# A change to a kernel

A Trainium2 kernel in raw Bass. Each change is traced through the code before it is run; then its result is given, and at the end why.

## The inputs

From the reference program:

~~~python
kernel_name = 'mk_xattn_ffn_d1_seqx_r8_05dd63'
~~~

The reference program's inputs, by name, type and shape:

~~~text
x: float32 [4, 256, 128]
ctx_1024: float32 [4, 256, 128]
mask_BxS2_bf1: bool [4, 256]
L0_xattn_g_x: float32 [128]
L0_xattn_b_x: float32 [128]
L0_xattn_g_l: float32 [128]
L0_xattn_b_l: float32 [128]
L0_xattn_Wq: float32 [128, 1024]
L0_xattn_Wkv: float32 [128, 2048]
L0_xattn_Wout: float32 [1024, 128]
L0_xattn_g_o: float32 [128]
L0_xattn_b_o: float32 [128]
L0_ffn_centroids: float32 [64, 128]
L0_ffn_expert_biases: float32 [64]
L0_ffn_Ws_up: float32 [128, 64]
L0_ffn_Ws_down: float32 [64, 128]
L0_ffn_W_up: float32 [64, 128, 64]
L0_ffn_W_down: float32 [64, 64, 128]
~~~

## The kernel

This version passes the check below. Parts that the changes do not touch are left out, as marked.

~~~python
import math
from contextlib import ExitStack
import concourse.bass as bass
from concourse import mybir
F32 = mybir.dt.float32
F32R = mybir.dt.float32r
F16 = mybir.dt.float16
U8 = mybir.dt.uint8
I32 = mybir.dt.int32
ALU = mybir.AluOpType
ACT = mybir.ActivationFunctionType
AX_X = mybir.AxisListType.X
P = 128
# ... lines 14 to 20 left out
def xattn_moe(nc, x, ctx_in, mask, g_x, b_x, g_l, b_l, wq, wkv, wout, g_o, b_o,
              centroids, expert_biases, ws_up, ws_down, w_up, w_down, out):
    B, S, D = x.shape
    T = B * S
    NT = T // P
    KEYS = 2 * S
    KT = KEYS // P
    QT = S // P
    DH = 64
    INNER = wq.shape[1]
    PAIRS = INNER // (2 * DH)
    SCALE = DH ** -0.5
    E, _, FF = w_up.shape
    FT = E * FF // P
    TILES = 2 * QT
    LEAD = 6
    assert D == P and TILES == 4 and KEYS == 512 and NT == 8 and LEAD % 2 == 0
    stack = ExitStack()
    with stack:
        def sem(name):
            return stack.enter_context(nc.semaphore(name))
# ... lines 42 to 51 left out
        (ident, one16, ident16, zeros16, cols, stats, mv, rs, shift, tmp, pick16, ones, range_v, neg_max, p_bias, ln_range, p_sum, p_rinv,
         ), top = lay(base, [
            ("ident", [P, P], F32), ("one16", [P, P], F16), ("ident16", [P, P], F16), ("zeros16", [P, 512], F16),
# ... lines 55 to 57 left out
            ("neg_max", [P, TILES], F32), ("p_bias", [P, TILES], F32), ("ln_range", [P, 1], F32), ("p_sum", [P, 2, TILES], F32),
            ("p_rinv", [P, 2, TILES], F32),
        ])
        step_base = top
        (tok, x_in, kvT, wqT, wkT), end1 = lay(step_base, [
            ("tok", [P, B, KT, P], F32), ("x_in", [P, NT, P], F32), ("kvT", [P, B, KEYS], F32),
            ("wqT", [P, PAIRS, P], F32), ("wkT", [P, PAIRS, 2, P], F32),
        ])
        (sc, prob, p16, pT, rinv_sb, ao), end2 = lay(step_base, [
            ("sc", [P, TILES, KEYS], F32), ("prob", [P, TILES, KEYS], F32),
            ("p16", [P, TILES, 2, KEYS], F16),
            ("pT", [P, 2, 2, 2 * KT, QT, P], F16), ("rinv_sb", [P, S], F32), ("ao", [P, S], F32),
        ])
        v_base = max(end1, end2)
        (v16, w_all, kv_hi, kv_lo, q_hi, q_lo, mask_add, wo_s), raw_base = lay(v_base, [
            ("v16", [P, B * KT, 2, INNER], F16),
            ("w_all", [P, PAIRS, 4, P], F32R),
            ("kv_hi", [P, B, KEYS], F32R), ("kv_lo", [P, B, KEYS], F32R),
            ("q_hi", [P, 2, T], F32R), ("q_lo", [P, 2, T], F32R),
            ("mask_add", [P, B, KEYS], F32), ("wo_s", [P, PAIRS, P], F32),
        ])
        v_end = v_base + B * KT * INNER * 4
# ... lines 80 to 83 left out
        (wq_s, wkv_s, wv_hi, wv_lo, mask_u8), end1 = lay(raw_base, [
            ("wq_s", [P, INNER], F32), ("wkv_s", [P, 2 * INNER], F32),
            ("wv_hi", [P, INNER], F32R), ("wv_lo", [P, INNER], F32R),
            ("mask_u8", [P, B, S], U8),
# ... lines 88 to 91 left out
        (x_res, go_row, bo_row, bias_row, cent, centT, wsu, wsd, wsd_hi, wsd_lo, w_sum, top8, x1,
         ), h_base = lay(v_base, [
# ... lines 94 to 96 left out
            ("w_sum", [P, 2, NT], F32), ("top8", [P, NT, 8], F32), ("x1", [P, NT, P], F32),
# ... lines 98 to 107 left out
        LAST = FT - LEAD
# ... lines 109 to 112 left out
            ("xh", [P, NT, P], F32), ("xfT", [P, T], F32), ("hs", [FF, T], F32),
            ("biased", [P, NT, E], F32), ("left", [P, NT, E], F32),
            ("gate", [P, NT, E], F32), ("combine", [P, NT, E], F32), ("cw16", [P, NT, 2, E], F16),
        ])
        assert SCRATCH <= FT - LEAD and end3 <= raw_base
        (sel16, h_hi, h_lo, cwT16, wd_hi, wd_lo, wu_hi, wu_lo, wsu_hi, wsu_lo, xf_hi, xf_lo), end3 = lay(step_base, [
            ("sel16", [P, E, FF], F16), ("h_hi", [P, 2, T], F32R), ("h_lo", [P, 2, T], F32R),
            ("cwT16", [P, T], F16), ("wd_hi", [P, 2, P], F32R), ("wd_lo", [P, 2, P], F32R),
            ("wu_hi", [P, 2, P], F32R), ("wu_lo", [P, 2, P], F32R),
            ("wsu_hi", [P, FF], F32R), ("wsu_lo", [P, FF], F32R),
            ("xf_hi", [P, T], F32R), ("xf_lo", [P, T], F32R),
# ... lines 124 to 131 stand in the diff
            return (0, 1)[n % 2] if n < 8 else (0, 1, 6, 7)[n % 4]
        def v_before(n):
# ... lines 134 to 142 stand in the diff
        spread_at = {3 * n: CLOSING + 2 + n for n in range(FT - 3 - CLOSING)}
        spread_at[3 * len(spread_at) + 2] = FT - 1
        closing = []
        for n, item in enumerate(halves):
            if n in spread_at:
                closing.append(("spread", spread_at[n], 0))
            closing.append(item)
        closing_low = []
        for what, tile, half in closing:
            if what == "spread":
                closing_low.append(("weigh", tile))
            elif what == "down" and half == 0:
                if tile + 1 < LAST:
                    closing_low.append(("low", tile + 1))
                if LAST <= tile + 2 < FT:
                    closing_low.append(("low", tile + 2))
        s_x = [sem("s_x0"), sem("s_x1")]
        s_ctx = [sem("s_ctx0"), sem("s_ctx1")]
        s_cols, s_mask = sem("s_cols"), sem("s_mask")
        s_wq, s_wk, s_wv, s_wo = sem("s_wq"), sem("s_wk"), sem("s_wv"), sem("s_wo")
# ... lines 163 to 169 stand in the diff
        s_var, s_std = sem("s_var"), sem("s_std")
        s_tok, s_tokc = sem("s_tok"), sem("s_tokc")
        s_shift, s_shift2 = sem("s_shift"), sem("s_shift2")
        s_tp, s_kvtp = sem("s_tp"), sem("s_kvtp")
        s_wT = sem("s_wT")
        s_kvT, s_kvhi, s_kvlo = sem("s_kvT"), sem("s_kvhi"), sem("s_kvlo")
        s_m, s_mhi, s_mlo = sem("s_m"), sem("s_mhi"), sem("s_mlo")
        s_wvhi, s_wvlo = sem("s_wvhi"), sem("s_wvlo")
        s_v, s_vhi, s_vlo = sem("s_v"), sem("s_vhi"), sem("s_vlo")
        s_maskadd = sem("s_maskadd")
# ... lines 180 to 186 stand in the diff
        s_outT, s_outTt, s_d2 = sem("s_outT"), sem("s_outTt"), sem("s_d2")
        s_var2, s_std2 = sem("s_var2"), sem("s_std2")
        s_biased = sem("s_biased")
        s_xh, s_xhT, s_xfT, s_xfhi, s_xflo = (sem("s_xh"), sem("s_xhT"), sem("s_xfT"), sem("s_xfhi"),
                                              sem("s_xflo"))
        s_cent, s_centT, s_aff, s_sigmoid = sem("s_cent"), sem("s_centT"), sem("s_aff"), sem("s_sigmoid")
        s_xres = sem("s_xres")
        s_cw, s_cwt, s_cwT, s_sel = sem("s_cw"), sem("s_cwt"), sem("s_cwT"), sem("s_sel")
        s_pick = sem("s_pick")
        s_sw, s_su, s_ssilu, s_shi, s_slo, s_sd = (sem("s_sw"), sem("s_su"), sem("s_ssilu"),
                                                   sem("s_shi"), sem("s_slo"), sem("s_sd"))
        s_wu, s_wd, s_pchain = sem("s_wu"), sem("s_wd"), sem("s_pchain")
# ... lines 199 to 210 left out
        def _(sp):
            def load_tokens(half):
                two = slice(2 * half, 2 * half + 2)
                sp.dma_start(x_in[:, QT * 2 * half:QT * 2 * (half + 1), :],
                             x[two, :, :].rearrange("b (q p) d -> p (b q) d", p=P)).then_inc(s_x[half], 16)
                for b in (2 * half, 2 * half + 1):
                    sp.dma_start(tok[:, b, 0:QT, :],
                                 ctx_in[b, :, :].rearrange("(q p) d -> p q d", p=P)).then_inc(s_ctx[half], 16)
            load_tokens(0)
            load_tokens(1)
            for i, v in enumerate((g_x, b_x, g_l, b_l)):
                sp.dma_start(cols[:, i:i + 1], col(v)).then_inc(s_cols, 16)
            sp.dma_start(wo_s[:, :, :], wout.rearrange("(r p) d -> p r d", p=P)).then_inc(s_wo, 16)
            sp.dma_start(mask_u8[:, :, :],
                         mask.rearrange("(o b) s -> o b s", o=1).broadcast_to([P, B, S])).then_inc(s_mask, 16)
            def load_experts(part):
                sp.dma_start(wup_s[:, bass.ds(part * (E // PAIRS), E // PAIRS), :],
                             w_up[bass.ds(part * (E // PAIRS), E // PAIRS), :, :].rearrange("e d f -> d e f"))\
                    .then_inc(s_wup, 16)
                sp.dma_start(wdn_s[:, bass.ds(part * (FT // PAIRS), FT // PAIRS), :],
# ... lines 231 to 243 stand in the diff
                        sp.wait_ge(s_maskadd, 1)
                        sp.wait_ge(s_vlo, CHUNKS)
                    load_experts(i // B)
            sp.wait_ge(s_av, STEPS - 2)
            sp.dma_start(x_res[:, :, :], x.rearrange("b (q p) d -> p (b q) d", p=P)).then_inc(s_late, 16)
            sp.dma_start(go_row[:, :], row(g_o).broadcast_to([P, P])).then_inc(s_late, 16)
            sp.dma_start(bo_row[:, :], row(b_o).broadcast_to([P, P])).then_inc(s_late, 16)
            sp.dma_start(bias_row[:, :], row(expert_biases).broadcast_to([P, E])).then_inc(s_late, 16)
            sp.dma_start(cent[:, :], centroids).then_inc(s_late, 16)
            sp.dma_start(wsu[:, :], ws_up).then_inc(s_late, 16)
            sp.dma_start(wsd[:, :], ws_down).then_inc(s_late, 16)
            for half in range(2):
                sp.wait_ge(s_y, half + 1)
                sp.dma_start(out.rearrange("b (q p) d -> p (b q) d", p=P)[:, 4 * half:4 * half + 4, :],
                             y_out[:, 4 * half:4 * half + 4, :]).then_inc(s_out, 16)
            sp.wait_ge(s_out, 32)
        LATE = 16 * 7
        @block.gpsimd
        def _(pool):
            pool.memset(ident[:, :], 0.0).then_inc(s_pool, 1)
# ... lines 264 to 271 left out
            for m, fill in ((ident, 1.0), (one16, 1.0), (ident16, 1.0 / RANGE16)):
# ... lines 273 to 276 left out
                pool.affine_select(out=pick16[:, :], in_=pick16[:, :], compare_op=ALU.not_equal,
                                   fill=1.0 / RANGE16, base=-part * E, pattern=[[-1, E]],
                                   channel_multiplier=1).then_inc(s_pick, 1)
                pool.wait_ge(s_pick, part + 2)
            pool.wait_ge(s_wvhi, 1)
            pool.tensor_tensor(wv_lo[:, :], wkv_s[:, INNER:2 * INNER], wv_hi[:, :].bitcast(F32),
                               ALU.subtract).then_inc(s_wvlo, 1)
            for b in range(B // 2, B):
                pool.wait_ge(s_kvhi, b + 1)
                pool.tensor_tensor(kv_lo[:, b, :], kvT[:, b, :], kv_hi[:, b, :].bitcast(F32), ALU.subtract)\
                    .then_inc(s_kvlo, 1)
# ... lines 288 to 311 stand in the diff
            pool.wait_ge(s_wout, PAIRS * B + 1)
            pool.tensor_copy(wsu_hi[:, :], wsu[:, :]).then_inc(s_sw, 1)
            pool.tensor_copy(wsd_hi[:, :], wsd[:, :]).then_inc(s_sw, 1)
            pool.wait_ge(s_sw, 2)
            pool.tensor_tensor(wsu_lo[:, :], wsu[:, :], wsu_hi[:, :].bitcast(F32), ALU.subtract).then_inc(s_sw, 1)
# ... lines 317 to 323 stand in the diff
                pool.tensor_tensor(lo, w[:, bass.ds(f * P, P)], hi.bitcast(F32), ALU.subtract)\
                    .then_inc(done, 1)
# ... lines 326 to 345 stand in the diff
            for f in range(2):
                split_up(f + LEAD, f % 2, LEAD + 2 * f)
                split_down(f, f % 2, LEAD + 2 * f + 1, guard=False)
            with pool.Fori(1, (FT - LEAD) // 2) as i:
                for u in range(2):
                    split_up(i * 2 + (u + LEAD), u, i * 4 + (LEAD + 2 * u))
                    split_down(i * 2 + u, u, i * 4 + (LEAD + 2 * u + 1))
            for f in range(LAST, FT):
                pool.tensor_copy(last_wd_hi[:, f - LAST, :], wdn_s[:, f, :]).then_inc(s_pchain, 1)
                pool.wait_ge(s_pchain, FT + f + 1)
                pool.tensor_tensor(last_wd_lo[:, f - LAST, :], wdn_s[:, f, :],
                                   last_wd_hi[:, f - LAST, :].bitcast(F32), ALU.subtract).then_inc(s_wd, 1)
        @block.scalar
        def _(act):
# ... lines 360 to 366 left out
            def evac_wk(g):
                act.wait_ge(s_tp, g + 1)
                for head in range(2):
                    cut = slice(head * DH, (head + 1) * DH)
                    act.activation(wkT[cut, 4 * g:4 * g + 4, head, :],
                                   ps[cut, SCORE_BANK + g, :].rearrange("p (r c) -> p r c", r=4),
                                   ACT.Copy).then_inc(s_wT, 1)
            def evac_wq(g):
                act.wait_ge(s_tp, g + 3)
                act.activation(wqT[:, 4 * g:4 * g + 4, :],
                               ps[:, SCORE_BANK + 2 + g, :].rearrange("p (r c) -> p r c", r=4),
                               ACT.Copy).then_inc(s_wT, 1)
            def normalise_context(b):
                if b % 2 == 0:
                    act.wait_ge(s_shift, b // 2 + 1)
                for q in range(QT):
                    j = b // 2 * NT + 4 + b % 2 * QT + q
# ... lines 384 to 386 left out
            def m_high(g):
                act.wait_ge(s_m, g + 1)
                act.activation(w_all[:, 2 * g:2 * g + 2, 0:2, :],
                               ps[:, SCORE_BANK + g, :].rearrange("p (r k c) -> p r k c", r=2, k=2),
                               ACT.Copy).then_inc(s_mhi, 1)
            def evac_tokens(b):
                act.wait_ge(s_kvtp, b + 1)
                for part in range(2):
                    act.activation(kvT[:, b, part * S:(part + 1) * S],
                                   ps[:, AV_BANK + b % 2, part * S:(part + 1) * S], ACT.Identity,
# ... lines 397 to 399 left out
            act.activation(tmp[:, 1, 0:1], ident[:, 0:1], ACT.Sqrt).then_inc(s_table, 1)
# ... lines 401 to 406 left out
            act.activation(wv_hi[:, :], wkv_s[:, INNER:2 * INNER], ACT.Copy).then_inc(s_wvhi, 1)
            act.activation(squares[:, :], wkv_s[:, INNER:2 * INNER], ACT.Square,
                           accum_out=range_v[:, 0:1]).then_inc(s_squares, 1)
            normalise_context(0)
            normalise_context(1)
            act.wait_ge(s_cols, 64)
            act.wait_ge(s_squares, 1)
            act.activation(squares[:, 0:4], cols[:, :], ACT.Square, accum_out=range_v[:, 1:2]).then_inc(s_squares, 1)
            evac_tokens(0)
            root(1)
            evac_tokens(1)
            m_high(0)
            normalise_context(2)
# ... lines 420 to 427 stand in the diff
                               scale=-1.0, accum_out=p_sum[:, i % 2, t:t + 1]).then_inc(s_exp, 1)
            def shift_range(i, t):
                act.wait_ge(s_masked, i * TILES + t + 2)
                if i:
# ... lines 432 to 442 stand in the diff
                act.activation(q_hi[:, head, half * 512:(half + 1) * 512], ps[:, bank, :],
                               ACT.Copy).then_inc(s_qhi, 1)
            for what, n in OPENING:
                if what == "v":
                    if n == 0:
                        act.wait_ge(s_range, 3)
                    act.wait_ge(s_v, n + 1)
                    act.activation(v16[:, n // 2, 0, n % 2 * 512:(n % 2 + 1) * 512], ps[:, v_bank(n), :], ACT.Copy,
                                   scale=range_v[:, 6:7]).then_inc(s_vhi, 1)
                elif what == "m":
                    m_high(n)
                elif what == "t":
# ... lines 455 to 462 stand in the diff
                    exp(0, n)
            def evac_out(half):
                act.wait_ge(s_wout, PAIRS * B - 1 + 2 * half)
                act.activation(outT[:, half * 512:(half + 1) * 512], ps[:, OUT_BANK + half, :], ACT.Copy)\
                    .then_inc(s_outT, 1)
            def root2(n, last):
                act.wait_ge(s_var2, last + 1)
                cut = slice(4 * n, 4 * last + 4)
                act.activation(rs[:, cut], tmp[:, 0, cut], ACT.Sqrt).then_inc(s_std2, 1)
            for i in range(1, STEPS):
                shift_range(i, 0)
                if 2 <= i <= STEPS - B + 1:
# ... lines 475 to 485 stand in the diff
            evac_out(1)
            root2(1, 2)
            def fill_selector(half):
                cut = slice(half * E // 2, (half + 1) * E // 2)
                act.activation(sel16[:, cut, :], pick16[:, cut].unsqueeze(2).broadcast_to([P, E // 2, FF]),
                               ACT.Copy).then_inc(s_sel, 1)
            act.wait_ge(s_pick, 3)
            fill_selector(0)
            def evac_xf(half):
                act.wait_ge(s_xhT, half + 1)
                act.activation(xfT[:, half * 512:(half + 1) * 512], ps[:, 4 + half, :], ACT.Copy)\
                    .then_inc(s_xfT, 1)
            def xf_high(half):
                act.wait_ge(s_xfT, half + 1)
                act.activation(xf_hi[:, half * 512:(half + 1) * 512], xfT[:, half * 512:(half + 1) * 512],
                               ACT.Copy).then_inc(s_xfhi, 1)
            act.wait_ge(s_shift2, 1)
            for j in range(4):
                ins = act.activation(xh[:, j, :], x1[:, j, :], ACT.Identity, bias=shift[:, j:j + 1],
# ... lines 505 to 519 left out
            def shared_high():
                act.wait_ge(s_ssilu, 1)
                act.activation(h_hi[0:FF, 1, :], hs[:, :], ACT.Copy).then_inc(s_shi, 1)
# ... lines 523 to 526 left out
            def h_high(f, u, guard=True):
# ... lines 528 to 530 left out
                act.activation(h_hi[:, u, :], h_all[:, bass.ds(f * T, T)], ACT.Copy).then_inc(s_hhi, 1)
# ... lines 532 to 551 left out
            for f in range(LAST, FT):
# ... lines 553 to 555 left out
                act.activation(last_hi[:, f - LAST, :], h[:, f, :], ACT.Copy).then_inc(s_hhi, 1)
# ... lines 557 to 559 left out
            act.activation(yT[:, 512:1024], ps[:, Y_BANK + 1, :], ACT.Copy).then_inc(s_yT[1], 1)
        @block.tensor
        def _(pe):
# ... lines 563 to 568 left out
            for g, (w, loaded) in enumerate(((wkv_s, s_wk), (wkv_s, s_wk), (wq_s, s_wq), (wq_s, s_wq))):
                pe.wait_ge(loaded, 16)
                for j in range(4):
                    r = 4 * (g % 2) + j
                    mm = pe.transpose(ps[:, SCORE_BANK + g, j * P:(j + 1) * P], w[:, r * P:(r + 1) * P],
                                      ident[:, :])
                mm.then_inc(s_tp, 1)
            def transpose_tokens(b):
                pe.wait_ge(s_tok, b + 1)
                pe.wait_ge(s_tokc, QT * (b + 1))
                if b >= 2:
                    pe.wait_ge(s_kvT, 2 * (b - 1))
                for j in range(KT):
                    mm = pe.transpose(ps[:, AV_BANK + b % 2, j * P:(j + 1) * P], tok[:, b, j, :],
                                      ident[:, :])
                mm.then_inc(s_kvtp, 1)
            pe.wait_ge(s_wT, 6)
            def head_matrices(g):
                for j in range(2):
                    r = 2 * g + j
                    mm = pe.matmul(ps[:, SCORE_BANK + g, j * 256:(j + 1) * 256], wqT[:, r, :],
                                   wkT[:, r, :, :], start=True, stop=True)
                mm.then_inc(s_m, 1)
# ... lines 592 to 597 left out
            def queries(pair, quarter, bank=Q_BANK):
                head, half = quarter % 2, quarter // 2
                rows = slice(2 * half, 2 * half + 2)
                three(ps[:, bank, :].rearrange("p (b s) -> p b s", b=2),
                      w_all[:, pair, head, :], w_all[:, pair, 2 + head, :],
                      kv_hi[:, rows, S:2 * S], kv_lo[:, rows, S:2 * S]).then_inc(s_q, 1)
            def scores(i, t):
                b = i % B
                head, qt = t // QT, t % QT
                at = b * S + qt * P
                three(ps[:, SCORE_BANK + (i * TILES + t) % SCORE_BANKS, :], q_hi[:, head, at:at + P], q_lo[:, head, at:at + P],
                      kv_hi[:, b, :], kv_lo[:, b, :]).then_inc(s_score, 1)
            pe.wait_ge(s_squares, 2)
            pe.matmul(ps[:, OUT_BANK, 0:2], ones[:, :], range_v[:, 0:2], start=True, stop=True).then_inc(s_range, 1)
            pe.wait_ge(s_wvlo, 1)
            pe.wait_ge(s_range, 2)
            for what, n in OPENING:
                if what == "v":
                    b, j, half = n // (2 * KT), n // 2 % KT, n % 2
                    if n % (2 * KT) == 0:
# ... lines 618 to 623 left out
                elif what == "t":
                    transpose_tokens(n)
                elif what == "q":
                    if n == 0:
                        pe.wait_ge(s_kvlo, B)
                        pe.wait_ge(s_mlo, PAIRS // 2)
                    if n >= 2:
                        pe.wait_ge(s_qlo, n - 1)
                    queries(0, n, SCORE_BANK + 2 + n % 2)
                elif what == "s":
                    if n == 0:
                        pe.wait_ge(s_qlo, 4)
                    if n >= SCORE_BANKS:
                        pe.wait_ge(s_masked, n + 1 - SCORE_BANKS)
# ... lines 638 to 645 stand in the diff
                for n, (j, v, p) in enumerate(terms):
                    for head in range(2):
                        cut = slice(head * DH, (head + 1) * DH)
                        mm = pe.matmul(ps[cut, AV_BANK, 0:S],
                                       v16[:, b * KT + j, v, pair * P + head * DH:pair * P + (head + 1) * DH],
                                       pT[:, i % 2, head, p * KT + j, :, :].rearrange("p q c -> p (q c)"),
                                       start=(n == 0), stop=(n == len(terms) - 1), skip_group_check=True)
# ... lines 653 to 667 stand in the diff
                pe.matmul(ps[:, OUT_BANK + at // 512, at % 512:at % 512 + S], wo_s[:, pair, :], ao[:, :],
                          start=False, stop=False, skip_group_check=True).then_inc(s_wout, 1)
            def turn_out(half, bank):
                pe.wait_ge(s_outT, half + 1)
                for j in range(4):
                    at = (4 * half + j) * P
                    mm = pe.transpose(ps[:, bank, j * P:(j + 1) * P], outT[:, at:at + P], ident[:, :])
                mm.then_inc(s_outTt, 1)
            pe.wait_ge(s_vlo, CHUNKS)
            pe.wait_ge(s_woscaled, 1)
            for n in range(2):
                mm = pe.matmul(ps[:, OUT_BANK + n, :], zeros16[:, 0:P], zeros16[:, :], start=True, stop=True)
            mm.then_inc(s_wout, 1)
            def score_step(i, t):
                if t == 0 and i % B == 0:
                    pe.wait_ge(s_qlo, i + 2)
                if t == 0 and i % B == 2:
                    pe.wait_ge(s_qlo, i + 2)
                pe.wait_ge(s_masked, i * TILES + t + 1 - SCORE_BANKS)
                scores(i, t)
            for i in range(1, STEPS + 2):
# ... lines 689 to 708 stand in the diff
                    mm = pe.transpose(ps[:, 4 + half, j * P:(j + 1) * P], xh[:, 4 * half + j, :], ident[:, :])
                mm.then_inc(s_xhT, 1)
            def affinities(half):
                if half == 0:
                    pe.wait_ge(s_centT, 1)
                pe.wait_ge(s_xfT, half + 1)
                for j in range(4):
                    at = (4 * half + j) * P
                    mm = pe.matmul(ps[:, 6 + half, j * E:(j + 1) * E], xfT[:, at:at + P], centT[:, :],
                                   start=True, stop=True)
                mm.then_inc(s_aff, 1)
# ... lines 720 to 723 left out
            def up_half(u, half, hi=wu_hi, lo=wu_lo):
                cut = slice(half * 512, (half + 1) * 512)
                return three(ps[:, U_BANK + 2 * u + half, :], hi[:, u, :], lo[:, u, :],
                             xf_hi[:, cut], xf_lo[:, cut])
            def up(f, u, hi=wu_hi, lo=wu_lo):
                pe.wait_ge(s_wu, f + 1)
                up_half(u, 0, hi, lo)
                up_half(u, 1, hi, lo).then_inc(s_u, 1)
# ... lines 732 to 737 left out
            pe.wait_ge(s_wu, 2)
# ... lines 739 to 745 left out
            def spread(f, guard=True):
# ... lines 747 to 749 left out
                for half in range(2):
                    mm = pe.matmul(ps[:, CW_BANK + half, :], w, cwT16[:, half * 512:(half + 1) * 512],
                                   start=True, stop=True)
                mm.then_inc(s_cwb, 1)
            def down_half(half, w_hi, w_lo, h_hi, h_lo):
                return three(ps[:, Y_BANK + half, :], w_hi, w_lo, h_hi, h_lo, start=False, stop=False)
            def down(f, u):
                pe.wait_ge(s_hlo, f + 1)
                pe.wait_ge(s_wd, f + 1)
                for half in range(2):
                    cut = slice(half * 512, (half + 1) * 512)
                    mm = down_half(half, wd_hi[:, u, :], wd_lo[:, u, :], h_hi[:, u, cut], h_lo[:, u, cut])
                mm.then_inc(s_down, 1)
            for f in range(2, LEAD):
                if f == LEAD - 2:
# ... lines 765 to 767 left out
                    for j in range(NT):
                        mm = pe.transpose(t16[:, j * P:(j + 1) * P],
                                          cw16[:, j, :, :].rearrange("p a e -> p (a e)"), one16[:, :])
                    mm.then_inc(s_cwt, 1)
# ... lines 772 to 776 left out
                if f < 4:
                    up(f, f % 2, wd_hi, wd_lo)
# ... lines 779 to 782 left out
            for half in range(2):
# ... lines 784 to 787 left out
                mm = pe.matmul(o, wsd_lo[:, :], h_hi[0:FF, 1, cut], start=False, stop=False,
                               skip_group_check=True)
            mm.then_inc(s_sd, 1)
# ... lines 791 to 797 left out
            for what, f, half in closing:
                cut = slice(half * 512, (half + 1) * 512)
                if what == "spread":
                    spread(f)
                elif what == "up":
                    if half == 0:
                        pe.wait_ge(s_silu, f - 1)
                        pe.wait_ge(s_wu, f + 1)
                    mm = up_half(f % 2, half)
                    if half == 1:
                        mm.then_inc(s_u, 1)
                else:
                    if half == 0:
                        pe.wait_ge(s_hlo, f + 1)
                        pe.wait_ge(s_wd, f + 1)
                    if f < LAST:
                        mm = down_half(half, wd_hi[:, f % 2, :], wd_lo[:, f % 2, :],
                                       h_hi[:, f % 2, cut], h_lo[:, f % 2, cut])
                    else:
                        mm = down_half(half, last_wd_hi[:, f - LAST, :], last_wd_lo[:, f - LAST, :],
                                       last_hi[:, f - LAST, cut], last_lo[:, f - LAST, cut])
                    if f < LAST and half == 1:
                        mm.then_inc(s_down, 1)
                    if f == FT - 1:
                        mm.then_inc(s_last, 1)
            for g in range(2):
                pe.wait_ge(s_yT[g], 1)
                for j in range(4):
                    mm = pe.transpose(ps[:, 2 + g, j * P:(j + 1) * P],
                                      yT[:, (4 * g + j) * P:(4 * g + j + 1) * P], ident[:, :])
                mm.then_inc(s_yt, 1)
        @block.vector
        def _(dve):
# ... lines 831 to 836 left out
            chain(dve.memset(mask_add[:, :, S:KEYS], 0.0))
            def inverse_std(w, done, at=0):
                r, v, t = rs[:, at:at + w], tmp[:, 0, at:at + w], tmp[:, 1, at:at + w]
                dve.wait_ge(*done)
# ... lines 841 to 857 left out
            def normalise(o, tile, j):
                return dve.tensor_scalar(o, tile, mv[:, j, 0:1], rs[:, j:j + 1], ALU.subtract, ALU.mult)
# ... lines 860 to 862 left out
            def spread_of(half):
                at = half * NT
                dve.wait_ge(s_ctx[half], 32)
                moments([tok[:, 2 * half + b, q, :] for b in range(2) for q in range(QT)], at + 4)
# ... lines 867 to 871 left out
            def normalise_half(half):
# ... lines 873 to 877 left out
                for b in (2 * half, 2 * half + 1):
                    for q in range(QT):
                        j = at + b % 2 * QT + q
                        ins = normalise(tok[:, b, QT + q, :], x_in[:, QT * b + q, :], j)
# ... lines 882 to 884 left out
            def split_tokens(b):
                dve.wait_ge(s_kvT, 2 * (b + 1))
                dve.tensor_copy(kv_hi[:, b, :], kvT[:, b, :]).then_inc(s_kvhi, 1)
                if b >= B // 2:
                    return
                dve.wait_ge(s_kvhi, b + 1)
                dve.tensor_tensor(kv_lo[:, b, :], kvT[:, b, :], kv_hi[:, b, :].bitcast(F32), ALU.subtract)\
                   .then_inc(s_kvlo, 1)
            def m_low(g):
                dve.wait_ge(s_mhi, g + 1)
                dve.tensor_tensor(w_all[:, 2 * g:2 * g + 2, 2:4, :],
                                  ps[:, SCORE_BANK + g, :].rearrange("p (r k c) -> p r k c", r=2, k=2),
                                  w_all[:, 2 * g:2 * g + 2, 0:2, :].bitcast(F32), ALU.subtract)\
                   .then_inc(s_mlo, 1)
            def value_range():
                bits = range_v[:, :].bitcast(I32)
                dve.wait_ge(s_range, 1)
                dve.tensor_copy(range_v[:, 2:4], ps[:, OUT_BANK, 0:2]).then_inc(s_range, 1)
# ... lines 903 to 927 left out
            def mask_scores(i, t):
                dve.wait_ge(s_score, i * TILES + t + 1)
                if i:
                    dve.wait_ge(s_exp, (i - 1) * TILES + t + 1)
                dve.sem_inc(s_held, 1)
                return dve.tensor_tensor_reduce(sc[:, t, :], ps[:, SCORE_BANK + (i * TILES + t) % SCORE_BANKS, :],
                                                mask_add[:, i % B, :], -SCALE, -LEAST, ALU.add, ALU.min,
                                                neg_max[:, t:t + 1]).then_inc(s_masked, 1)
            def invert(i):
                dve.wait_ge(s_exp, (i + 1) * TILES)
# ... lines 938 to 952 stand in the diff
                cut = slice(half * 512, (half + 1) * 512)
                dve.tensor_tensor(q_lo[:, head, cut], ps[:, bank, :], q_hi[:, head, cut].bitcast(F32),
                                  ALU.subtract).then_inc(s_qlo, 1)
            dve.wait_ge(s_range, 3)
            for what, n in OPENING:
                if what == "v":
                    dve.wait_ge(s_vhi, n + 1)
                    here = (slice(None), n // 2, slice(n % 2 * 512, (n % 2 + 1) * 512))
                    dve.scalar_tensor_tensor(out=v16[:, here[1], 1, here[2]], in0=ps[:, v_bank(n), :],
                                             scalar=range_v[:, 6:7], in1=v16[:, here[1], 0, here[2]],
                                             op0=ALU.mult, op1=ALU.subtract).then_inc(s_vlo, 1)
                elif what == "m":
                    m_low(n)
                elif what == "t":
                    split_tokens(n)
                elif what == "q":
                    q_low(n, n, SCORE_BANK + 2 + n % 2)
                elif what == "s":
                    if n == 0:
                        dve.wait_ge(s_mask, 16)
                        dve.tensor_scalar(mask_add[:, :, 0:S], mask_u8[:, :, :], -MASKED, MASKED, ALU.mult, ALU.add)\
                           .then_inc(s_maskadd, 1)
# ... lines 975 to 981 stand in the diff
                    dve.wait_ge(s_outTt, half + 1)
                    moments(turned[half], 4 * n)
                else:
                    moments([x1[:, 4 * half + j, :] for j in range(4)], 4 * n)
                dve.tensor_scalar(tmp[:, 0, 4 * n:4 * n + 4], mv[:, 4 * n:4 * n + 4, 1], EPS, None, ALU.add)\
                   .then_inc(s_var2, 1)
            def centre_and_gain(half):
                n = 2 * half
                dve.wait_ge(s_late, LATE)
                for j in range(4):
                    chain(dve.scalar_tensor_tensor(out=x1[:, 4 * half + j, :], in0=turned[half][j],
                                                   scalar=mv[:, 4 * n + j, 0:1],
                                                   in1=go_row[:, :], op0=ALU.subtract, op1=ALU.mult))
            def residual(half):
# ... lines 996 to 998 left out
                for j in range(4):
                    chain(dve.scalar_tensor_tensor(out=x1[:, 4 * half + j, :], in0=x1[:, 4 * half + j, :],
                                                   scalar=rs[:, 4 * n + j:4 * n + j + 1],
                                                   in1=x_res[:, 4 * half + j, :], op0=ALU.mult, op1=ALU.add))
                chained()
            def expert_input():
                inverse_std(4, (s_std2, 3), 12)
                for j in range(4):
                    ins = normalise(xh[:, 4 + j, :], x1[:, 4 + j, :], 12 + j)
                    if j < 3:
                        chain(ins)
                ins.then_inc(s_xh, 1)
            for i in range(1, STEPS):
                if i >= 3:
# ... lines 1013 to 1026 stand in the diff
            normalise_out(STEPS - 1)
            residual(0)
            variances(1)
            dve.wait_ge(s_cent, 1)
            dve.tensor_copy(centT[:, :], ps[:, AV_BANK, 0:E]).then_inc(s_centT, 1)
            variances(2)
            inverse_std(8, (s_std2, 2), 4)
            dve.scalar_tensor_tensor(out=shift[:, 0:4], in0=mv[:, 4:8, 0], scalar=-1.0,
                                     in1=rs[:, 4:8], op0=ALU.mult, op1=ALU.mult).then_inc(s_shift2, 1)
            centre_and_gain(1)
            residual(1)
            variances(3)
            def take(half):
                rows = slice(4 * half, 4 * half + 4)
                if half == 1:
                    cut = slice(half * 512, (half + 1) * 512)
                    dve.wait_ge(s_xfhi, half + 1)
                    dve.tensor_tensor(xf_lo[:, cut], xfT[:, cut], xf_hi[:, cut].bitcast(F32), ALU.subtract)\
# ... lines 1045 to 1079 left out
            dve.tensor_tensor(cw16[:, :, 1, :], combine[:, :, :], cw16[:, :, 0, :], ALU.subtract)\
# ... lines 1081 to 1088 left out
            def h_low(f, u):
                dve.wait_ge(s_hhi, f + 1)
                dve.tensor_tensor(h_lo[:, u, :], h_all[:, bass.ds(f * T, T)], h_hi[:, u, :].bitcast(F32), ALU.subtract)\
                   .then_inc(s_hlo, 1)
            dve.wait_ge(s_shi, 1)
            dve.tensor_tensor(h_lo[0:FF, 1, :], hs[:, :], h_hi[0:FF, 1, :].bitcast(F32), ALU.subtract)\
# ... lines 1095 to 1102 left out
            for what, f in closing_low:
                if what == "weigh":
                    weigh(f)
                elif f < LAST:
                    h_low(f, f % 2)
                else:
                    dve.wait_ge(s_hhi, f + 1)
                    dve.tensor_tensor(last_lo[:, f - LAST, :], h[:, f, :], last_hi[:, f - LAST, :].bitcast(F32),
                                      ALU.subtract).then_inc(s_hlo, 1)
            dve.wait_ge(s_last, 1)
            dve.tensor_copy(yT[:, 0:512], ps[:, Y_BANK, :]).then_inc(s_yT[0], 1)
            for half in range(2):
                dve.wait_ge(s_yt, half + 1)
                dve.tensor_tensor(y_out[:, 4 * half:4 * half + 4, :],
                                  ps[:, 2 + half, :].rearrange("p (j d) -> p j d", j=4),
                                  x1[:, 4 * half:4 * half + 4, :], ALU.add).then_inc(s_y, 1)
# ... lines 1119 to 1139 left out
~~~

## The check

Each version is built for the chip and then run in the instruction-level simulator with its race detector on. The run must end, and the outputs must be finite and agree with the reference within bounds. A version can fail by a data race, a semaphore race, a deadlock, NaN or inf, wrong values, a read of memory that it has not written, or a refusal by the build. The simulator fills memory that was never written with NaN and refuses most reads of bytes that still belong to an earlier tile.

## Change 1, to the kernel above

~~~diff
--- before.py
+++ after.py
@@ -124,8 +124,10 @@
         ])
         assert end3 <= v_base
         ps = stack.enter_context(nc.psum_tensor("ps", [P, 8, 512], F32))
-        OUT_BANK, SCORE_BANK, INV_BANK, AV_BANK, Q_BANK = 0, 2, 5, 6, 7
+        OUT_BANK, SCORE_BANK, TURN_BANK, AV_BANK, Q_BANK = 0, 2, 5, 6, 7
         SCORE_BANKS = 3
+        DMA_TILES = TILES - 1
+        LAST_TILE = TILES - 1
         STEPS = PAIRS * B
         U_BANK, CW_BANK, Y_BANK = 2, 6, 0
         def v_bank(n):
@@ -134,9 +136,9 @@
             return max((m for m in range(n) if v_bank(m) == v_bank(n)), default=None)
         CHUNKS = 2 * B * KT
         between = {1: ["t2"], 2: ["m1"], 3: ["t3", "m2"], 5: ["m3"], 7: ["q0"], 8: ["q1"], 9: ["q2"], 10: ["q3"], 13: ["s0"], 14: ["s1"],
-                   16: ["s2", "b0"], 17: ["x0", "x1"], 18: ["s3", "b2"], 19: ["h0"], 20: ["x2"], 21: ["h1"], 23: ["x3"]}
+                   16: ["s2", "b0"], 17: ["x0", "x1"], 18: ["s3", "b2"], 20: ["x2"], 22: ["x3"]}
         OPENING = [item for n in range(CHUNKS) for item in [f"v{n}"] + between.get(n, [])]
-        OPENING = [(item.rstrip("0123456789"), int(item.lstrip("vtmqsxbh"))) for item in OPENING]
+        OPENING = [(item.rstrip("0123456789"), int(item.lstrip("vtmqsxb"))) for item in OPENING]
         CLOSING = LAST - 10
         halves = [(what, tile, half) for f in range(CLOSING, FT) for what, tile in (("up", f + LEAD), ("down", f))
                   for half in range(2) if tile < FT]
@@ -163,7 +165,7 @@
         s_late = sem("s_late")
         s_wup, s_wdn = sem("s_wup"), sem("s_wdn")
         s_squares, s_range = sem("s_squares"), sem("s_range")
-        s_turned = [sem(f"s_turned{t}") for t in range(TILES)]
+        s_turned = [sem(f"s_turned{t}") for t in range(DMA_TILES)]
         s_pool = sem("s_pool")
         s_dve = sem("s_dve")
         s_table = sem("s_table")
@@ -180,7 +182,8 @@
         s_held = sem("s_held")
         s_score, s_masked, s_exp = sem("s_score"), sem("s_masked"), sem("s_exp")
         s_bias, s_rinv = sem("s_bias"), sem("s_rinv")
-        s_phi_act, s_phi_pool, s_plo = sem("s_phi_act"), sem("s_phi_pool"), sem("s_plo")
+        s_phi, s_plo = sem("s_phi"), sem("s_plo")
+        s_lastT, s_lastThi, s_lastTlo = sem("s_lastT"), sem("s_lastThi"), sem("s_lastTlo")
         s_av, s_rb, s_rbsb, s_ao, s_wout, s_woscaled = (sem("s_av"), sem("s_rb"), sem("s_rbsb"), sem("s_ao"), sem("s_wout"),
                                                        sem("s_woscaled"))
         s_q, s_qhi, s_qlo = sem("s_q"), sem("s_qhi"), sem("s_qlo")
@@ -231,13 +234,13 @@
                              w_down[bass.ds(part * (E // PAIRS), E // PAIRS), :, :]
                              .rearrange("(t two) f d -> (two f) t d", two=2)).then_inc(s_wdn, 16)
             def turn_p(i, t):
-                sp.wait_ge(s_plo, i * TILES + t + 1)
+                sp.wait_ge(s_plo, i * DMA_TILES + t + 1)
                 if t == 0 and i >= 2:
                     sp.wait_ge(s_av, i - 1)
                 sp.dma_start_transpose(pT[:, i % 2, t // QT, :, t % QT, :],
                                        p16[:, t, :, :].rearrange("p a k -> p (a k)")).then_inc(s_turned[t], 16)
             for i in range(STEPS):
-                for t in range(TILES):
+                for t in range(DMA_TILES):
                     turn_p(i, t)
                 if i % B == 2:
                     if i == 2:
@@ -288,24 +291,16 @@
             pool.wait_ge(s_wo, 16)
             pool.wait_ge(s_range, 3)
             pool.tensor_scalar(wo_s[:, :, :], wo_s[:, :, :], range_v[:, 7:8], None, ALU.mult).then_inc(s_woscaled, 1)
-            def split_high(i, t):
+            def split(i, t):
                 pool.wait_ge(s_exp, i * TILES + t + 1)
                 if i:
                     pool.wait_ge(s_turned[t], 16 * i)
-                pool.tensor_copy(p16[:, t, 0, :], prob[:, t, :]).then_inc(s_phi_pool, 1)
-            def split_low(i, t):
-                if t < 2:
-                    pool.wait_ge(s_phi_act, i * 2 + t + 1)
-                else:
-                    pool.wait_ge(s_phi_pool, i * 2 + t - 1)
+                pool.tensor_copy(p16[:, t, 0, :], prob[:, t, :]).then_inc(s_phi, 1)
+                pool.wait_ge(s_phi, i * DMA_TILES + t + 1)
                 pool.tensor_tensor(p16[:, t, 1, :], prob[:, t, :], p16[:, t, 0, :], ALU.subtract).then_inc(s_plo, 1)
             for i in range(STEPS):
-                split_low(i, 0)
-                split_low(i, 1)
-                split_high(i, 2)
-                split_high(i, 3)
-                split_low(i, 2)
-                split_low(i, 3)
+                for t in range(DMA_TILES):
+                    split(i, t)
             pool.wait_ge(s_late, LATE)
             pool.tensor_tensor(x_res[:, :, :], x_res[:, :, :],
                                bo_row[:, :].unsqueeze(1).broadcast_to([P, NT, P]), ALU.add).then_inc(s_xres, 1)
@@ -317,7 +312,7 @@
             pool.tensor_tensor(wsd_lo[:, :], wsd[:, :], wsd_hi[:, :].bitcast(F32), ALU.subtract).then_inc(s_sw, 1)
             up_cols = wup_s[:, :, :].rearrange("p e f -> p (e f)")
             down_cols = wdn_s[:, :, :].rearrange("p t d -> p (t d)")
-            def split(w, hi, lo, f, n, done):
+            def split_weight(w, hi, lo, f, n, done):
                 pool.tensor_copy(hi, w[:, bass.ds(f * P, P)]).then_inc(s_pchain, 1)
                 pool.wait_ge(s_pchain, n + 1)
                 pool.sem_inc(s_held, 1)
@@ -326,20 +321,20 @@
             def split_up(f, u, n, guard=True):
                 if guard:
                     pool.wait_ge(s_u, f - 1)
-                split(up_cols, wu_hi[:, u, :], wu_lo[:, u, :], f, n, s_wu)
+                split_weight(up_cols, wu_hi[:, u, :], wu_lo[:, u, :], f, n, s_wu)
             def split_down(f, u, n, guard=True):
                 if guard:
                     pool.wait_ge(s_down, f - 1)
-                split(down_cols, wd_hi[:, u, :], wd_lo[:, u, :], f, n, s_wd)
+                split_weight(down_cols, wd_hi[:, u, :], wd_lo[:, u, :], f, n, s_wd)
             pool.wait_ge(s_wup, 16 * PAIRS)
             pool.wait_ge(s_wdn, 16 * PAIRS)
             split_up(0, 0, 0, guard=False)
             split_up(1, 1, 1, guard=False)
-            split(up_cols, wd_hi[:, 0, :], wd_lo[:, 0, :], 2, 2, s_wu)
+            split_weight(up_cols, wd_hi[:, 0, :], wd_lo[:, 0, :], 2, 2, s_wu)
             pool.wait_ge(s_xfhi, 1)
             pool.tensor_tensor(xf_lo[:, 0:512], xfT[:, 0:512], xf_hi[:, 0:512].bitcast(F32), ALU.subtract)\
                 .then_inc(s_xflo, 1)
-            split(up_cols, wd_hi[:, 1, :], wd_lo[:, 1, :], 3, 3, s_wu)
+            split_weight(up_cols, wd_hi[:, 1, :], wd_lo[:, 1, :], 3, 3, s_wu)
             for f in range(4, LEAD):
                 pool.wait_ge(s_u, f - 3)
                 split_up(f, f % 2, f, guard=False)
@@ -420,8 +415,10 @@
             normalise_context(3)
             def exp(i, t):
                 act.wait_ge(s_bias, i * 2 + t // 2 + 1)
-                if i:
-                    act.wait_ge(s_plo, (i - 1) * TILES + t + 1)
+                if i and t < DMA_TILES:
+                    act.wait_ge(s_plo, (i - 1) * DMA_TILES + t + 1)
+                elif i:
+                    act.wait_ge(s_lastT, i)
                 if i >= 2 and t == 0:
                     act.wait_ge(s_rinv, i - 1)
                 act.activation(prob[:, t, :], sc[:, t, :], ACT.Exp, bias=p_bias[:, t:t + 1],
@@ -432,11 +429,12 @@
                     act.wait_ge(s_exp, (i - 1) * TILES + t + 2)
                 act.activation(p_bias[:, t:t + 2], neg_max[:, t:t + 2], ACT.Identity, bias=ln_range[:, 0:1])\
                     .then_inc(s_bias, 1)
-            def split_high(i, t):
-                act.wait_ge(s_exp, i * TILES + t + 1)
-                if i:
-                    act.wait_ge(s_turned[t], 16 * i)
-                act.activation(p16[:, t, 0, :], prob[:, t, :], ACT.Copy).then_inc(s_phi_act, 1)
+            def last_high(i):
+                act.wait_ge(s_lastT, i + 1)
+                if i >= 2:
+                    act.wait_ge(s_av, i - 1)
+                act.activation(pT[:, i % 2, LAST_TILE // QT, 0:KT, LAST_TILE % QT, :],
+                               ps[:, TURN_BANK, :].rearrange("p (j c) -> p j c", j=KT), ACT.Copy).then_inc(s_lastThi, 1)
             def q_high(c, quarter, bank=Q_BANK):
                 act.wait_ge(s_q, c + 1)
                 head, half = quarter % 2, quarter // 2
@@ -455,8 +453,6 @@
                     evac_tokens(n)
                 elif what == "q":
                     q_high(n, n, SCORE_BANK + 2 + n % 2)
-                elif what == "h":
-                    split_high(0, n)
                 elif what == "b":
                     shift_range(0, n)
                 elif what == "x":
@@ -475,11 +471,11 @@
                     q_high(i + 2, (i - 2) % B)
                 exp(i, 0)
                 exp(i, 1)
-                split_high(i, 0)
                 shift_range(i, 2)
-                split_high(i, 1)
                 exp(i, 2)
                 exp(i, 3)
+                last_high(i - 1)
+            last_high(STEPS - 1)
             act.activation(cols[:, 0:1], ident[:, 0:1], ACT.Sqrt).then_inc(s_table, 1)
             evac_out(0)
             root2(0, 0)
@@ -638,8 +634,9 @@
                     scores(0, n)
             def attend(i):
                 pair, b = i // B, i % B
-                for t in range(TILES):
+                for t in range(DMA_TILES):
                     pe.wait_ge(s_turned[t], 16 * (i + 1))
+                pe.wait_ge(s_lastTlo, i + 1)
                 if i:
                     pe.wait_ge(s_ao, i)
                 terms = [(j, v, p) for v, p in ((0, 0), (0, 1), (1, 0)) for j in range(KT)]
@@ -653,15 +650,24 @@
                 mm.then_inc(s_av, 1)
             def spread_inverse(i):
                 pe.wait_ge(s_rinv, i + 1)
+                pe.wait_ge(s_qlo, min(i + 5, STEPS))
                 if i:
                     pe.wait_ge(s_rbsb, i)
                 for qt in range(QT):
                     for head in range(2):
                         t = head * QT + qt
-                        mm = pe.matmul(ps[head * DH:(head + 1) * DH, INV_BANK, qt * P:(qt + 1) * P],
+                        mm = pe.matmul(ps[head * DH:(head + 1) * DH, Q_BANK, qt * P:(qt + 1) * P],
                                        p_rinv[:, i % 2, t:t + 1].broadcast_to([P, DH]), ident[:, :],
                                        start=True, stop=True)
                 mm.then_inc(s_rb, 1)
+            def turn_last(i):
+                pe.wait_ge(s_exp, (i + 1) * TILES)
+                if i:
+                    pe.wait_ge(s_lastTlo, i)
+                for j in range(KT):
+                    mm = pe.transpose(ps[:, TURN_BANK, j * P:(j + 1) * P], prob[:, LAST_TILE, j * P:(j + 1) * P],
+                                      ident[:, :])
+                mm.then_inc(s_lastT, 1)
             def project(i):
                 pe.wait_ge(s_ao, i + 1)
                 pair, at = i // B, i % B * S
@@ -689,20 +695,25 @@
                 if i < STEPS:
                     for t in range(TILES):
                         score_step(i, t)
+                if i <= STEPS:
+                    turn_last(i - 1)
                 if i >= 2:
                     spread_inverse(i - 2)
                     attend(i - 2)
                 if i >= 3:
                     project(i - 3)
                 if i <= STEPS - B:
-                    pe.wait_ge(s_qlo, i + 3)
+                    if i == 1:
+                        pe.wait_ge(s_qlo, B)
+                    else:
+                        pe.wait_ge(s_rbsb, i - 1)
                     queries((i + 3) // B, (i - 1) % B)
                 if i == STEPS + 1:
                     turn_out(0, Q_BANK)
             project(STEPS - 1)
             pe.wait_ge(s_late, LATE)
             pe.transpose(ps[:, AV_BANK, 0:E], cent[:, :], ident[0:E, 0:E]).then_inc(s_cent, 1)
-            turn_out(1, INV_BANK)
+            turn_out(1, TURN_BANK)
             def turn_input(half):
                 pe.wait_ge(s_xh, half + 1)
                 for j in range(4):
@@ -938,15 +949,22 @@
                 if i >= 2:
                     dve.wait_ge(s_rb, i - 1)
                 dve.reciprocal(p_rinv[:, i % 2, :], p_sum[:, i % 2, :]).then_inc(s_rinv, 1)
-            def normalise_out(i):
+            def take_inverse(i):
                 dve.wait_ge(s_rb, i + 1)
                 if i:
                     dve.wait_ge(s_ao, i)
-                dve.tensor_copy(rinv_sb[:, :], ps[:, INV_BANK, 0:S]).then_inc(s_rbsb, 1)
+                dve.tensor_copy(rinv_sb[:, :], ps[:, Q_BANK, 0:S]).then_inc(s_rbsb, 1)
+            def normalise_out(i):
                 dve.wait_ge(s_av, i + 1)
                 dve.wait_ge(s_rbsb, i + 1)
                 dve.wait_ge(s_wout, i + 1)
                 dve.tensor_tensor(ao[:, :], ps[:, AV_BANK, 0:S], rinv_sb[:, :], ALU.mult).then_inc(s_ao, 1)
+            def last_low(i):
+                dve.wait_ge(s_lastThi, i + 1)
+                dve.tensor_tensor(pT[:, i % 2, LAST_TILE // QT, KT:2 * KT, LAST_TILE % QT, :],
+                                  ps[:, TURN_BANK, :].rearrange("p (j c) -> p j c", j=KT),
+                                  pT[:, i % 2, LAST_TILE // QT, 0:KT, LAST_TILE % QT, :], ALU.subtract)\
+                   .then_inc(s_lastTlo, 1)
             def q_low(c, quarter, bank=Q_BANK):
                 dve.wait_ge(s_qhi, c + 1)
                 head, half = quarter % 2, quarter // 2
@@ -975,7 +993,7 @@
                         dve.wait_ge(s_maskadd, 1)
                         chained()
                     mask_scores(0, n)
-            turned = [[ps[:, bank, j * P:(j + 1) * P] for j in range(4)] for bank in (Q_BANK, INV_BANK)]
+            turned = [[ps[:, bank, j * P:(j + 1) * P] for j in range(4)] for bank in (Q_BANK, TURN_BANK)]
             def variances(n):
                 half = n // 2
                 if n % 2 == 0:
@@ -1013,14 +1031,22 @@
                     normalise_out(i - 3)
                 mask_scores(i, 0)
                 mask_scores(i, 1)
+                if i >= 2:
+                    last_low(i - 2)
+                if 2 <= i <= STEPS - B + 1:
+                    q_low(i + 2, (i - 2) % B)
                 mask_scores(i, 2)
                 mask_scores(i, 3)
+                if i >= 2:
+                    take_inverse(i - 2)
                 invert(i - 1)
-                if 2 <= i <= STEPS - B + 1:
-                    q_low(i + 2, (i - 2) % B)
             normalise_out(STEPS - 3)
+            last_low(STEPS - 2)
+            take_inverse(STEPS - 2)
             invert(STEPS - 1)
+            last_low(STEPS - 1)
             normalise_out(STEPS - 2)
+            take_inverse(STEPS - 1)
             variances(0)
             inverse_std(4, (s_std2, 1), 0)
             centre_and_gain(0)
~~~

### Trace

1. The diff in order.
 - Bank 5 is renamed TURN_BANK; DMA_TILES = 3 and LAST_TILE = 3 are new.
 - OPENING loses h0 and h1.
 - `s_turned` shrinks to 3. `s_phi` replaces the two phi semaphores, and `s_lastT`, `s_lastThi`, `s_lastTlo` are new.
 - SP `turn_p` runs 3 tiles with `s_plo` counts of i*3+t+1.
 - Pool `split` does the high and low parts of tiles 0..2; the weight helper becomes `split_weight`.
 - ACT: the waits of `exp` change, `last_high` is new and `split_high` is gone.
 - PE: `attend` waits on 3 turned semaphores and `s_lastTlo`. `spread_inverse` moves from bank 5 to Q_BANK (7). `turn_last` is new in bank 5. `queries` waits on `s_rbsb`. `turn_out(1)` uses TURN_BANK.
 - DVE: `take_inverse` is cut out of `normalise_out`, `last_low` is new and the loop is reordered.

2. Sizes: 4 batches and 1024-wide halves of V chunks (n%2*512) give INNER 1024, PAIRS 8, STEPS 32.

3. Pool and SP counts. `split(i,t)` increments `s_phi` and `s_plo` once each, and its wait `i*3+t+1` matches: i=0,t=0 waits 1; i=31,t=2 waits 96. `turn_p` waits for the same `s_plo` values. Rewriting p16 waits for `s_turned[t]` 16*i, and each t still has its own semaphore. `turn_p` t=0 waits `s_av` i-1, which protects the pT slot for all three tiles, since SP issues in order. The p16 path closes.

4. Who makes pT for tile 3? `turn_last(i)` waits `s_exp` 4(i+1) and transposes four 128x128 fp32 blocks of `prob[:, 3]` into bank 5, exactly 512 columns. `last_high` copies to `pT[:, i%2, 1, 0:4, 1, :]`, and `last_low` writes 4:8 by subtraction. The DMA's layout puts hi in blocks 0:KT and lo in KT:2KT, the same as `p * KT + j` in `attend`. The DVE operation has one PSUM input, and its fp16 output lies in SBUF. Shapes are [P,4,128] on each side. Legal.

5. Bank 5 order: PE writes, ACT reads after `s_lastT`, DVE reads after `s_lastThi`, and the next `turn_last(i)` waits `s_lastTlo` i. Does the opening leave a reader behind? q1 and q3 use bank 5, and s0 waits `s_qlo` 4 before `turn_last(0)`. The slot of pT is protected by `s_av` i-1 in `last_high`, and `last_low` follows that. prob tile 3 is rewritten only after `s_lastT` i. Ordered.

6. Is there a cycle at a middle trip, i=10?
 - PE: scores(10), then `turn_last(9)` needs `s_exp` 40 (ACT trip 9) and `s_lastTlo` 9, which is `last_low(8)` in DVE trip 10 after two masks. That one needs `last_high(8)`, ACT trip 9.
 - `spread_inverse(8)` needs `s_rinv` 9 (DVE trip 9) and `s_qlo` 13, from `q_low(12)` in DVE trip 10, before mask 2. `q_high(12)` needs `s_q` 13, the query issued in PE trip 9.
 - `attend(8)` needs `s_lastTlo` 9 and `s_ao` 8, from `normalise_out(7)` at the start of DVE trip 10, which needs `s_av` 8, `s_rbsb` 8 and `s_wout` 8, all from trip 9.
 - Queries wait `s_rbsb` 9: `take_inverse(8)` in DVE trip 10 after `s_rb` 9, already issued by PE.
 - ACT `exp(10,3)` waits `s_lastT` 10, which is `turn_last(9)`. Every edge goes back to earlier work.

7. First trips. i=1: `turn_last(0)` needs `s_exp` 4 from the opening; queries wait `s_qlo` 4 and fill bank 7, and all V chunks were already drained through `s_vlo` CHUNKS. i=2: `spread_inverse(0)` waits `s_qlo` 5, so `q_low(4)` has read bank 7. Then queries wait `s_rbsb` 1, so `take_inverse(0)` has read it. The sharing of Q_BANK holds here.

8. Last query trips. i=28 issues the 32nd query. At i=29 `spread_inverse(27)` waits `s_qlo` 32, from `q_low(31)` in DVE trip 29. For i=30..33 the minimum caps it at 32, and `s_rbsb` protects each earlier inverse.

9. Drain on DVE: `normalise_out(29)`, `last_low(30)`, `take_inverse(30)`, `invert(31)`, `last_low(31)`, `normalise_out(30)`, `take_inverse(31)`, `variances(0)`. PE trip 33: `spread_inverse(31)` (s_rinv 32, s_rbsb 31), `attend(31)` (s_lastTlo 32, s_ao 31), `project(30)` (s_ao 31), then `turn_out(0, Q_BANK)`. Each wait is produced, so there is no hang.

10. That last call also writes bank 7. Is it held until `take_inverse(31)` has read the inverse left there by `spread_inverse(31)`? `turn_out` waits only `pe.wait_ge(s_outT, 1)`. That comes from ACT's `evac_out(0)`, which waits `s_wout` 31: the initial 1 plus projects 0..29. ACT's earlier work, `last_high(31)`, waits `s_lastT` 32 and `s_av` 30. Nothing there concerns `s_rbsb` 32.

11. Could PE's own waits imply the read? The strongest is `s_ao` 31, incremented by `normalise_out(30)`. `take_inverse(31)` stands after it on DVE: `dve.tensor_copy(rinv_sb[:, :], ps[:, Q_BANK, 0:S])`. So `s_ao` 31 proves nothing about that copy. `s_lastTlo` 32 is earlier still. `project(31)` waits `s_ao` 32, which would cover it, but stands after the loop, hence after `turn_out(0)`. The first two transposes overwrite columns 0:256, exactly what the copy reads, and any of the four shares bank and quadrants with it. The Trainium skill's page "PSUM — Partial Sum Buffer" says a TensorE write and a VectorE read of one bank × quadrant at once raise PSUM_COLLISION and can return wrong data. In the code before, the inverse was in bank 5, so this pair did not meet.

12. The other half, `turn_out(1, TURN_BANK)`, follows `attend(31)`, whose `s_lastTlo` 32 proves bank 5 was read. That one is ordered.

13. Forecast: the counts and the steady loop hold, but the final reuse of bank 7 by `turn_out(0)` has no ordering against `take_inverse(31)`. The missing edge exists on every schedule, so a race report should be the first failure; stale or overwritten inverse values would only follow if the timing actually crosses.

Verdict before the run: it fails with a data race (chance of passing: 5 in 100).

### Result

The version failed with a data race.

~~~text
PsumBankConflict: PSUM bank conflict (core 0): PE WRITE(ps) and the earlier DVE READ(ps) both use PSUM bank 7, partitions 0-31, and nothing orders them: the earlier instruction is DVE instruction #523 and engine PE is only synchronized with DVE instructions through #522.
Prior Instruction I-5913 : DVE TensorCopy wait:S[s_ao]>=31 out=[dt.float32@rinv_sb_76_set:[[256, 128], [1, 256]]] in=[dt.float32@ps_set+3584:[[4096, 128], [1, 256]]]  update:S[s_rbsb]++1
Current Instruction I-4330 :  PE Matmult wait:S[s_outT]>=1 out=[dt.float32@ps_set+3584:[[4096, 128], [1, 128]]] in=[dt.float32@ident_49_set:[[128, 128], [1, 128]], dt.float32@outT_108_set:[[1024, 128], [1, 128]]] start_tensor_calc=True stop_tensor_calc=True is_transpose=True tile_size=(128, 128) tile_position=(0, 0) 
~~~

## Trying a fix

Steps 10 and 11 found this. DVE instruction #523 is `take_inverse(31)`, the TensorCopy waiting `s_ao` 31; the PE Matmult waiting `s_outT` 1 is the first transpose of `turn_out(0, Q_BANK)`. PE knows DVE only through #522, `normalise_out(30)`; `s_rbsb` 32 supplies the missing edge.

~~~diff
--- before.py
+++ after.py
@@ -710,4 +710,5 @@
                     queries((i + 3) // B, (i - 1) % B)
                 if i == STEPS + 1:
+                    pe.wait_ge(s_rbsb, STEPS)
                     turn_out(0, Q_BANK)
             project(STEPS - 1)
~~~

The 32nd increment of `s_rbsb` comes from `take_inverse(31)`, so bank 7 is read before PE overwrites it. That copy needs `s_rb` 32 and `s_ao` 31, whose PE work is already issued in trip 33, and it precedes `variances(0)` on DVE; no cycle appears. Bank 5 is already covered by `s_lastTlo` 32. The remaining risk is a later conflict that the early stop hid, or an effect of left-out lines. Chance of passing: 90 in 100.

The patched version passed the check.

The run confirms that `s_rbsb` 32 closes the race and that the run ends, though not on a chip. The patch cures the fault and gives up only the overlap of `turn_out(0)` with the copy. The same wait in ACT before `evac_out(0)` looks possible but untested; it would hold the evacuation too. Of the PE work behind that copy, `spread_inverse(31)` is issued in trip 33; the work behind `s_ao` 31, `attend(30)` and `project(29)`, was issued in trip 32.

## Why change 1 failed

The rule that decides the case is the message's, and the Trainium skill's PSUM page agrees: two engines on one bank × quadrant at once collide, so the later access needs an order after the earlier one. Before the change the inverse lay in `INV_BANK` (5), so this call met no reader of it in bank 7.

On a chip the overlap depends on timing. The 24 matmuls of `attend(31)` stand between `s_ao` 31 and the transpose, so the copy would likely finish first (not run).

The trace in hindsight. The forecast was right, and steps 10 and 11 decided the case. Step 12 rightly cleared bank 5. Step 2 slips where it says "1024-wide halves of V chunks": `n % 2 * 512` makes each half 512 wide, while INNER 1024, PAIRS 8 and STEPS 32 still hold. The patched version keeps the bank 7 sharing of queries and inverse and the bank 5 turn, so what steps 5 to 9 say about order and hangs is confirmed for the simulator only.

To carry over. When a buffer moves into a PSUM bank shared with other uses, check every later access by another engine to the same quadrants of that bank, the one-off calls at the end of the loop included, for an order after the last access before it. A semaphore incremented just before that last access on its own engine does not prove that it has ended.
